# A change to a kernel

A Trainium2 kernel in raw Bass. Each change is traced through the code before it is run; then its result is given, and at the end why.

## The inputs

From the reference program:

~~~python
kernel_name = 'mk_decoder_postln_d1_seqx_r8_881c36'
~~~

The reference program's inputs, by name, type and shape:

~~~text
x: float32 [64, 128, 128]
ctx_768: float32 [64, 120, 96]
mask_BxS2_bf1: bool [64, 120]
L0_attn_Wq: float32 [128, 128]
L0_attn_Wk: float32 [128, 128]
L0_attn_Wv: float32 [128, 128]
L0_xattn_g_norm: float32 [128]
L0_xattn_null_kv: float32 [2, 64]
L0_xattn_Wq: float32 [128, 1024]
L0_xattn_Wkv: float32 [96, 2048]
L0_xattn_Wout: float32 [1024, 128]
L0_xattn_g_out: float32 [128]
L0_ffn_Wg: float32 [8, 128]
L0_ffn_W1: float32 [8, 128, 512]
L0_ffn_W2: float32 [8, 256, 128]
~~~

## The kernel

This version passes the check below. Parts that the changes do not touch are left out, as marked.

~~~python
from contextlib import ExitStack
import concourse.bass as bass
from concourse import mybir
F32 = mybir.dt.float32
F32R = mybir.dt.float32r
BF16 = mybir.dt.bfloat16
I32 = mybir.dt.int32
U8 = mybir.dt.uint8
ALU = mybir.AluOpType
ACT = mybir.ActivationFunctionType
AX_X = mybir.AxisListType.X
B, T, D = 64, 128, 128
S2, C = 120, 96
H, E = 16, 64
KEYS = S2 + 1
CA = C + 2
NULL_ROW, MASK_ROW = C, C + 1
GB = 4
NG = B // GB
HH = H // 2
HB = HH // 2
X, K2, FI = 8, 2, 256
TOKENS = B * T
CAP = int(TOKENS * K2 * 1.25 / X)
SLOTS = X * CAP
# ... lines 26 to 35 stand in the diff
    def enter(self, i, start, per):
        self.loop = (i, start, per, self.n)
    def leave(self, turns):
        i, start, per, n0 = self.loop
        assert self.n - n0 == per, (self.n - n0, per)
        self.n, self.loop = n0 + per * turns, None
    def link(self, ins):
        ins.then_inc(self.sem, 1)
        self.n += 1
        if self.loop is None:
            self.eng.wait_ge(self.sem, self.n)
        else:
            i, start, per, _ = self.loop
            self.eng.wait_ge(self.sem, i * per + (self.n - start * per))
# ... lines 50 to 52 left out
def decoder(nc, x, ctx_in, mask, wq_s, wk_s, wv_s, g_norm, null_kv, wq_c, wkv, wout, g_out, wg, w1, w2, out):
    with ExitStack() as stack:
        def sb(name, shape, dt=F32):
            return stack.enter_context(nc.sbuf_tensor(name, shape, dt))
        def pair(name):
# ... lines 58 to 65 stand in the diff
        ident = sb("ident", [128, 128])
        causal = sb("causal", [T, T])
        before = sb("before", [128, 128], BF16)
# ... lines 69 to 75 stand in the diff
        G_hi, G_lo = sb("G_hi", [D, H, CA], F32R), sb("G_lo", [D, H, CA], F32R)
        wv_aug = sb("wv_aug", [CA, H * E])
        wv_hi, wv_lo = sb("wv_hi", [CA, H * E], F32R), sb("wv_lo", [CA, H * E], F32R)
        wout_sb = sb("wout_sb", [128, H * E // 128, D])
# ... lines 80 to 85 left out
        w1_all = sb("w1_all", [D, X, 2 * FI])
        w2_all = sb("w2_all", [128, X, FI // 128, D])
# ... lines 88 to 95 left out
        r1 = sb("r1", [T, GB, D])
        st6 = sb("st6", [T, GB, 6])
        mv1 = sb("mv1", [T, GB, 2])
        rs1, rn1 = sb("rs1", [T, GB]), sb("rn1", [T, 2, GB])
        lnt = sb("lnt", [T, 3, GB])
# ... lines 101 to 106 left out
        A = sb("A", [128, H, GB, T])
# ... lines 108 to 110 left out
        P = [sb(f"P{i}", [T, H, KEYS]) for i in range(2)]
        PT = sb("PT", [KEYS, HH, T])
        total = [sb(f"total{i}", [T, HH]) for i in range(2)]
        rec = [sb(f"rec{i}", [T, HH]) for i in range(2)]
        OT = sb("OT", [128, 8, T])
# ... lines 116 to 122 stand in the diff
        eq, L2 = sb("eq", [T, GB, X]), sb("L2", [T, GB, X])
        r12 = sb("r12", [T, 2, GB])
        oh = sb("oh", [T, 2, GB, X])
        picked = sb("picked", [T, GB, X], BF16)
        dlt, ex, gate = sb("dlt", [T, GB]), sb("ex", [T, GB]), sb("gate", [T, 2, GB])
        pos, taken = sb("pos", [T, GB, X]), sb("taken", [T, X])
        at = sb("at", [T, 2, GB, X])
# ... lines 130 to 140 stand in the diff
                       sS_masked r1_done r1_var x1_done x2_done mask_col picked_done rank_read slots_done dlt_done r2_var
                       probs_done probs_normed v_kept PT_kept a_kept OT_kept
                       xT_kept sA_kept sV_kept sP_done sPT_kept x1T_kept ctxT_kept x2T_kept logits_kept ex_done
                       out_rstd x1_rstd x2_rstd x1_saved x1T_split ctxT_split scatters_sent
                       dve_chain pool_chain act_chain waited""".split():
# ... lines 146 to 154 left out
            wqT, wkT = eb("wqT", [128, 8, D]), eb("wkT", [128, 8, CA])
        xgT_hi, xgT_lo = sb("xgT_hi", [D, SG], F32R), sb("xgT_lo", [D, SG], F32R)
# ... lines 157 to 177 stand in the diff
                return True, True, True
            c = GB * g + k
# ... lines 180 to 182 left out
        def routes(g):
            return not isinstance(g, int) or 1 <= g <= NG
# ... lines 185 to 188 left out
        def all_groups(eng, group, chain=None, links=0):
# ... lines 190 to 195 left out
            if chain:
                chain.leave(NG - 3)
            group(NG - 1)
# ... lines 199 to 204 stand in the diff
        def _(sp):
            sp.dma_start(x_raw[:], x[0:GB].rearrange("b t d -> t b d")).then_inc(s["x_in"], 16)
            for dst, src in ((wq_a[:], wq_s), (wk_a[:], wk_s), (wv_self[:], wv_s)):
                sp.dma_start(dst, src).then_inc(s["self_in"], 16)
            sp.dma_start(wg_sb[:], wg).then_inc(s["self_in"], 16)
            for dst, src in ((wq_sb[:], wq_c), (wk_aug[0:C, :], wkv[:, 0:H * E])):
                sp.dma_start(dst, src).then_inc(s["cross_in"], 16)
            sp.dma_start(mask_u8[:], mask).then_inc(s["mask_in"], 16)
            sp.wait_ge(s["zero_set"], 1)
            sp.dma_start(ctx_rows[0:S2, :, 0:C], ctx_in[0:GB].rearrange("b j c -> j b c")).then_inc(s["ctx_in"], 16)
            for dst, kv in ((wk_aug, 0), (wv_aug, 1)):
                sp.dma_start(dst[NULL_ROW:NULL_ROW + 1, :].rearrange("o (h e) -> o h e", h=H),
                             null_kv[kv:kv + 1, :].unsqueeze(1).broadcast_to([1, H, E])).then_inc(s["small_in"], 16)
            sp.dma_start(g_col[:], g_norm.rearrange("(d o) -> d o", o=1)).then_inc(s["small_in"], 16)
# ... lines 219 to 227 stand in the diff
            sp.dma_start(x_raw[:], x[GB:2 * GB].rearrange("b t d -> t b d")).then_inc(s["x_in"], 16)
            def group(g):
                def batches(dram, i):
                    part = dram[i * GB:(i + 1) * GB] if isinstance(i, int) else dram[bass.ds(i * GB, GB)]
                    return part.rearrange("b j c -> j b c")
                if more(g):
                    sp.wait_ge(s["ctxT_done"], g + 1)
                    sp.dma_start(ctx_rows[0:S2, :, 0:C], batches(ctx_in, g + 1)).then_inc(s["ctx_in"], 16)
                if routes(g):
# ... lines 237 to 243 stand in the diff
            group(0)
            group(1)
            with sp.Fori(2, NG - 2) as g:
                group(g)
            group(NG - 2)
# ... lines 249 to 273 stand in the diff
            out_rows = out.rearrange("b t d -> (b t) d")
            def token_pair(i):
                for u in range(2):
                    t = 2 * i + u
# ... lines 278 to 283 stand in the diff
                token_pair(i)
            for t in (NG - 2, NG - 1):
                sp.wait_ge(s["out_ready"], t + 1)
# ... lines 287 to 293 stand in the diff
            chain.link(pool.memset(ident[:], 0.0))
            pool.affine_select(out=ident[:], in_=ident[:], pattern=[[-1, 128]], compare_op=ALU.not_equal,
                               fill=1.0, base=0, channel_multiplier=1).then_inc(s["ident_set"], 1)
            pool.wait_ge(s["ident_set"], 1)
# ... lines 298 to 300 left out
            null_mark = ctx_rows[:, :, NULL_ROW:NULL_ROW + 1]
            chain.link(pool.affine_select(out=null_mark, in_=null_mark, pattern=[[0, GB], [0, 1]], compare_op=ALU.not_equal,
# ... lines 303 to 308 stand in the diff
            for t in (before, ones_b):
                chain.link(pool.memset(t[:], 1.0))
# ... lines 311 to 319 left out
            def rsqrt(dst, var, plus):
                alone(pool)
                chain.link(pool.tensor_scalar(plus, var, EPS, None, ALU.add))
                return pool.tensor_tensor(dst, plus, neg_half[:, 0:dst.shape[1]], ALU.pow)
            def self_norm(g):
# ... lines 325 to 329 left out
                rsqrt(rn1[:, 1, :], lnt[:, 2, :], lnt[:, 0, :]).then_inc(s["x1_rstd"], 1)
            def split(hi, lo, whole, done):
                alone(pool)
                chain.link(pool.tensor_copy(hi, whole))
# ... lines 334 to 340 stand in the diff
                part = P[par][:, HH * half:HH * (half + 1), :]
                pool.tensor_tensor(part, part, rec[half][:].unsqueeze(2).broadcast_to([T, HH, KEYS]),
                                   ALU.mult).then_inc(s["probs_normed"], 1)
            def scatter(b):
# ... lines 345 to 351 stand in the diff
                    c, p, q = live(g, k)
# ... lines 353 to 355 left out
                    if q:
                        pool.wait_ge(s["out_var"], GB * g + (k - 1))
                        rsqrt(rs_o[:], mv_o[:, 1:2], lne_o[:]).then_inc(s["out_rstd"], 1)
# ... lines 359 to 365 left out
                    if k == 1 and routes(g):
                        pool.wait_ge(s["r2_var"], g)
                        rsqrt(rs2[:], mv2[:, :, 1], lne2[:]).then_inc(s["x2_rstd"], 1)
                    if k == 1 and (not isinstance(g, int) or g < NG):
                        if routes(g):
                            pool.wait_ge(s["r2_done"], GB * g)
                        alone(pool)
# ... lines 373 to 427 stand in the diff
                return nc.scalar.activation(dst, src, ACT.Copy, **kw)
            def self_xT(g):
                act.wait_ge(s["xT_done"], g + 1)
                copy(xT[:].rearrange("p b t -> p (b t)"), ps_w[:, F, :]).then_inc(s["xT_kept"], 1)
            def self_AV(g):
                act.wait_ge(s["sA_done"], g + 1)
                copy(sA[:].rearrange("p b t -> p (b t)"), ps_w[:, F, :]).then_inc(s["sA_kept"], 1)
                act.wait_ge(s["sV_done"], g + 1)
                copy(sV[:].rearrange("p b t -> p (b t)"), ps_w[:, W, :]).then_inc(s["sV_kept"], 1)
# ... lines 437 to 451 left out
            def keep_A(g, heads):
                for h in heads:
                    act.wait_ge(s["a_done"], g * H + (h + 1))
                    nc.scalar.activation(A[:CA, h].rearrange("p b t -> p (b t)"), ps_w[:CA, bank_of(h), :], ACT.Identity,
                                         bias=row_bias[:, 0:1]).then_inc(s["a_kept"], 1)
# ... lines 457 to 472 left out
            def exp_half(cnt, k, half):
                act.wait_ge(s["shifted_done"], cnt + (half + 1))
                nc.scalar.activation(P[k % 2][:, HH * half:HH * (half + 1), :].rearrange("p h j -> p (h j)"),
                                     shifted[half][:].rearrange("p b h j -> p (b h j)"), ACT.Exp,
                                     scale=(rn1[:, 0, k:k + 1])).then_inc(s["probs_done"], 1)
# ... lines 478 to 534 left out
            all_groups(act, group)
# ... lines 536 to 541 stand in the diff
                    act.wait_ge(s["inp_done"], t + 1)
                    if not isinstance(t, int) or t >= 1:
                        act.wait_ge(s["hid_done"], t)
# ... lines 545 to 569 stand in the diff
            chain.link(v.tensor_copy(mask_f[:], mask_u8[:]))
            v.tensor_scalar(mask_f[:], mask_f[:], 1.0, -MASKED, ALU.subtract, ALU.mult).then_inc(s["setup_mask"], 1)
            dve.wait_ge(s["setup_T"], 4)
            chain.link(v.tensor_copy(maskT[:], ps_s[:S2, 1, 128:128 + B]))
# ... lines 574 to 580 stand in the diff
                chain.link(v.tensor_tensor(sS[:], ps_w[:, F, :].rearrange("p (b t) -> p b t", b=GB),
                                           causal[:].unsqueeze(1).broadcast_to([T, GB, T]), ALU.add))
                v.tensor_reduce(s_nmax[:], sS[:], AX_X, ALU.max, negate=True).then_inc(s["sS_masked"], 1)
            def self_residual(g):
                dve.wait_ge(s["sPV_done"], g + 1)
                dve.wait_ge(s["x_in"], g * 16 + 16)
# ... lines 587 to 614 left out
            dve.wait_ge(s["consts"], 1)
            self_mask(0)
            dve.wait_ge(s["small_in"], 16 * 5)
            for half in range(2):
                dve.wait_ge(s["setup_G"], half + 1)
                ps = ps_v if half == 0 else ps_t
                flat = shifted[0][:].rearrange("p b h j -> p (b h j)")[:, 0:HH * CA]
                whole = flat.rearrange("p (i b c) -> p b i c", b=2, c=CA)
                chain.link(v.tensor_scalar(whole, heads4(ps, D, CA), g_col[:, 0:1], float(E) ** -0.5, ALU.mult, ALU.mult))
# ... lines 624 to 638 stand in the diff
                chain.link(v.tensor_reduce(top[:], scores, AX_X, ALU.max))
                if p:
                    dve.wait_ge(s["probs_done"], cnt + (half - 1))
                v.tensor_tensor(shifted[half][:], scores, top[:].unsqueeze(3).broadcast_to([T, 2, HB, KEYS]),
                                ALU.subtract).then_inc(s["shifted_done"], 1)
            def sum_probs(m, par, half):
                dve.wait_ge(s["probs_done"], m)
                part = P[par][:, HH * half:HH * (half + 1), :]
# ... lines 647 to 649 left out
            def route_top2(g):
                dve.wait_ge(s["logits_kept"], g)
                revs = rev[:].unsqueeze(1).broadcast_to([T, GB, X])
                for j in range(2):
                    src = logits[:] if j == 0 else L2[:]
# ... lines 655 to 663 left out
            def route_ranks(g):
# ... lines 665 to 667 left out
                v.tensor_tensor(taken[:], taken[:], ranks[:, GB, :], ALU.add).then_inc(s["rank_read"], 1)
            def route_slots(g):
# ... lines 670 to 673 left out
                chain.link(v.reciprocal(gate[:, 0, :], gate[:, 0, :]))
                chain.link(v.tensor_reduce(place[:], at[:], AX_X, ALU.add))
                chain.link(v.tensor_tensor(gate[:, 1, :], ex[:], gate[:, 0, :], ALU.mult))
# ... lines 677 to 688 stand in the diff
                    cnt = 2 * GB * g + 2 * k
# ... lines 690 to 755 left out
            all_groups(dve, group, chain, DVE_LINKS)
            route_ranks(NG)
            route_slots(NG)
# ... lines 759 to 764 stand in the diff
                    dve.wait_ge(s["gates_done"], t + 1)
                    dve.wait_ge(s["gelu_done"], t + 1)
# ... lines 767 to 822 stand in the diff
            def turn(dst, src):
                rows = src.shape[0]
                return nc.tensor.transpose(dst, src, ident[:rows, :rows])
# ... lines 826 to 829 left out
            def self_xT(g):
                pe.wait_ge(s["x_in"], g * 16 + 16)
# ... lines 832 to 887 left out
            pe.wait_ge(s["cross_in"], 16 * 2)
            for j in range(8):
                last = turn(ps_v[:, j // 4, 128 * (j % 4):128 * (j % 4 + 1)], wq_sb[:, 128 * j:128 * (j + 1)])
            last.then_inc(s["setup_T"], 1)
            pe.wait_ge(s["small_in"], 16 * 5)
            for j in range(8):
                last = turn(ps_t[:, j // 4, CA * (j % 4):CA * (j % 4 + 1)], wk_aug[:, 128 * j:128 * (j + 1)])
            last.then_inc(s["setup_T"], 1)
# ... lines 896 to 901 stand in the diff
                for i in range(HB):
# ... lines 903 to 906 left out
                last.then_inc(s["setup_G"], 1)
# ... lines 908 to 930 left out
            def group(g):
                for k in range(GB):
                    c, p, q = live(g, k)
                    cnt = 2 * GB * g + 2 * k
                    done = GB * g + k
# ... lines 936 to 1025 left out
                    if k == 3 and more(g):
                        project(g + 1, range(10, H))
                        pe.wait_ge(s["a_kept"], g * H + (H + 15))
                    if k == 3 and routes(g):
# ... lines 1030 to 1033 left out
                        for b in range(GB + 1):
                            for a in range(min(b + 1, GB)):
# ... lines 1036 to 1050 stand in the diff
                pe.wait_ge(s["xg_lo_kept"], t + 1)
                if not isinstance(t, int) or t >= 1:
                    pe.wait_ge(s["hid_done"], t)
                for b in range(4):
# ... lines 1055 to 1057 left out
                    if b == 1:
                        last.then_inc(s["inp_done"], 1)
                last.then_inc(s["gates_done"], 1)
# ... lines 1061 to 1071 stand in the diff
                for u in range(2 * GPX):
                    t = 2 * GPX * i + u
                    if u % GPX == 0:
# ... lines 1075 to 1081 stand in the diff
            expert_pair(0)
            with pe.Fori(1, X // 2 - 1) as i:
# ... lines 1084 to 1091 stand in the diff
def kernel(**inputs):
    import numpy as _np
# ... lines 1094 to 1106 left out
~~~

## The check

Each version is built for the chip and then run in the instruction-level simulator with its race detector on. The run must end, and the outputs must be finite and agree with the reference within bounds. A version can fail by a data race, a semaphore race, a deadlock, NaN or inf, wrong values, a read of memory that it has not written, or a refusal by the build. The simulator fills memory that was never written with NaN and refuses most reads of bytes that still belong to an earlier tile.

## Change 1, to the kernel above

~~~diff
--- before.py
+++ after.py
@@ -26,10 +26,13 @@
 SG = 512
 GPX = CAP // SG
 MASKED = -float(2 ** 100)
-SKIP = float(2 * SLOTS)
+SKIP = 2 * SLOTS
 EPS = 1e-5
 BANK = 512
-assert CAP % SG == 0 and GPX % 2 == 1
+DW = D + 2
+FILL_ROWS = 1024
+RING = GPX
+assert CAP % SG == 0 and GPX % 2 == 1 and SKIP > TOKENS * K2
 class Chain:
     def __init__(self, eng, sem):
         self.eng, self.sem, self.n, self.loop = eng, sem, 0, None
@@ -58,8 +61,8 @@
             return stack.enter_context(nc.psum_tensor(name, [128, 2, BANK], F32))
         def sem(name):
             return stack.enter_context(nc.semaphore(name))
-        xs_d = nc.dram_tensor("routed_rows", [SLOTS, D], F32, kind="Internal").ap()
-        ys_d = nc.dram_tensor("expert_rows", [SLOTS, D], F32, kind="Internal").ap()
+        xs_d = nc.dram_tensor("routed_rows", [SLOTS, DW], F32, kind="Internal").ap()
+        ys_d = nc.dram_tensor("result_rows", [TOKENS * K2, D], F32, kind="Internal").ap()
         x2_d = nc.dram_tensor("tokens_x2", [TOKENS, D], F32, kind="Internal").ap()
         ps_s, ps_t, ps_v, ps_w = pair("ps_scores"), pair("ps_turned"), pair("ps_values"), pair("ps_work")
         W, F = 0, 1
@@ -69,7 +72,8 @@
         ones_b = sb("ones_b", [128, 128], BF16)
         rev = sb("rev", [128, X])
         neg_half = sb("neg_half", [128, GB])
-        zeros = sb("zeros", [128, 2048])
+        zeros = sb("zeros", [128, FILL_ROWS * D // 128])
+        unused = sb("unused", [128, FILL_ROWS // 128, DW])
         row_bias = sb("row_bias", [CA, 1])
         wqk = sb("wqk", [D, D])
         wv_self = sb("wv_self", [D, D])
@@ -116,7 +120,8 @@
         st_o, mv_o, rs_o, lne_o = sb("st_o", [T, 6]), sb("mv_o", [T, 2]), sb("rs_o", [T, 1]), sb("lne_o", [T, 1])
         centred = sb("centred", [T, D])
         r2, mv2, rs2, lne2 = sb("r2", [T, GB, D]), sb("mv2", [T, GB, 2]), sb("rs2", [T, GB]), sb("lne2", [T, GB])
-        x2 = sb("x2", [T, GB, D])
+        routed = sb("routed", [T, 2, GB, DW])
+        x2 = routed[:, 0, :, 0:D]
         x2T = sb("x2T", [D, GB, T])
         logits = sb("logits", [T, GB, X])
         m12 = sb("m12", [T, 2, GB])
@@ -130,11 +135,10 @@
         place, first, over = sb("place", [T, 2, GB]), sb("first", [T, 2, GB]), sb("over", [T, 2, GB])
         slot_f = sb("slot_f", [T, 2, GB])
         slot = sb("slot", [T, 2, GB], I32)
-        back_all = sb("back_all", [T, NG, 2 * GB])
-        gate_all = sb("gate_all", [T, NG, 2 * GB])
+        result_row = sb("result_row", [T, 2, GB])
         s = {}
-        for name in """self_in cross_in small_in wout_in ffn_in mask_in ident_set zero_set consts setup_T setup_Ts setup_qk setup_G setup_Gs setup_mask setup_done
-                       x_in ctx_in xs_zeroed x2_saved scattered
+        for name in """self_in cross_in small_in wout_in ffn_in mask_in ident_set unused_set rows_set token_no zero_set consts setup_T setup_Ts setup_qk setup_G setup_Gs setup_mask setup_done wv_split
+                       x_in ctx_in xs_filled ys_filled x2_saved scattered
                        scores_done v_done PT_done a_done pv_done wout_done
                        xT_done sA_done sV_done sS_done sPT_done sPV_done x1T_done ctxT_done x2T_done logits_done rank_done
                        shifted_done totals_done out_centred out_var r2_done
@@ -157,21 +161,27 @@
         w1_hi = [sb(f"w1_hi{i}", [D, 2 * FI], F32R) for i in range(2)]
         w1_lo = [sb(f"w1_lo{i}", [D, 2 * FI], F32R) for i in range(2)]
         w2_e = [sb(f"w2_e{i}", [128, 2, D]) for i in range(2)]
-        act_u = A[:, 0:2].rearrange("p h b t -> p h (b t)")
-        hid = [A[:, 2 + 2 * i:4 + 2 * i].rearrange("p h b t -> p h (b t)") for i in range(2)]
-        yg = [A[:, 6 + i] for i in range(2)]
-        xg = [A[:, 8 + i] for i in range(2)]
-        for name in """xg_in0 xg_in1 xgT_done xg_hi_kept xg_lo_kept inp_done gates_done gelu_done hid_done y_done y_kept yg_out0 yg_out1 w_split
-                       x2_back0 x2_back1 y_back0 y_back1 idx_set r3_summed r3_var r3_rstd out_ready out_saved0 out_saved1 gathers_sent""".split():
+        flat_A = A[:].rearrange("p h b t -> p (h b t)")
+        place_A = [0]
+        def in_A(*shape):
+            at, size = place_A[0], shape[0] * shape[1]
+            place_A[0] = at + size
+            assert place_A[0] <= H * GB * T
+            return flat_A[:, at:at + size].rearrange("p (r n) -> p r n", n=shape[1])
+        act_u = in_A(2, SG)
+        hid = [in_A(2, SG) for _ in range(2)]
+        yg = [in_A(4, D) for _ in range(2)]
+        xg = [in_A(4, DW) for _ in range(RING)]
+        for name in """xg_in0 xg_in1 xg_in2 xg_in3 xg_in4 w1_hi_kept xgT_done xg_hi_kept xg_lo_kept inp_done gates_done gelu_done hid_done y_done y_kept yg_out0 yg_out1 w_split
+                       x2_back0 x2_back1 y_back0 y_back1 r3_summed r3_var r3_rstd out_ready out_saved0 out_saved1""".split():
             s[name] = sem(name)
-        idx = [sb(f"idx{i}", [T, 2 * GB], I32) for i in range(2)]
         flat_P = [P[i][:].rearrange("p h j -> p (h j)") for i in range(2)]
-        yb = [flat_P[i][:, 0:2 * GB * D].rearrange("p (j b d) -> p j b d", j=2, b=GB) for i in range(2)]
+        yb = [flat_P[i][:, 0:2 * GB * D].rearrange("p (b j d) -> p b j d", j=2, b=GB) for i in range(2)]
         final = [flat_P[i][:, 2 * GB * D:3 * GB * D].rearrange("p (b d) -> p b d", b=GB) for i in range(2)]
         x2b = [shifted[i][:].rearrange("p b h j -> p (b h j)")[:, 0:GB * D].rearrange("p (b d) -> p b d", b=GB) for i in range(2)]
-        r3 = sb("r3", [T, GB, D])
-        gate_t = sb("gate_t", [T, 2 * GB])
-        mv3, rs3, lne3 = sb("mv3", [T, GB, 2]), sb("rs3", [T, GB]), sb("lne3", [T, GB])
+        r3 = [r1, r2]
+        mv3 = [mv1, mv2]
+        rs3, lne3, nb3 = [rs1, rs2], lnt[:, 0, :], [sb(f"nb3_{i}", [T, GB]) for i in range(2)]
         block = stack.enter_context(nc.Block())
         def live(g, k):
             if not isinstance(g, int):
@@ -199,6 +209,8 @@
             group(NG)
         def alone(eng):
             eng.sem_inc(s["waited"], 1)
+        def scatter_count(t, par):
+            return t * 32 + (64 - 32 * par)
         def heads4(ps, rows, width):
             return ps[:rows, :, 0:HB * width].rearrange("p b (h e) -> p b h e", h=HB)
         @block.sync
@@ -219,9 +231,11 @@
             sp.dma_start(g_out_bc[:], g_out.rearrange("(o d) -> o d", o=1).broadcast_to([T, D])).then_inc(s["small_in"], 16)
             sp.dma_start(wv_aug[0:C, :], wkv[:, H * E:2 * H * E]).then_inc(s["small_in"], 16)
             sp.dma_start(wout_sb[:], wout.rearrange("(j p) d -> p j d", p=128)).then_inc(s["wout_in"], 16)
-            rows = 2048 * 128 // D
-            for z in range(SLOTS // rows):
-                sp.dma_start(xs_d[z * rows:(z + 1) * rows].rearrange("(p r) d -> p (r d)", p=128), zeros[:]).then_inc(s["xs_zeroed"], 16)
+            sp.wait_ge(s["unused_set"], 1)
+            for dram, rows, src, done in ((xs_d, SLOTS, unused[:].rearrange("p r d -> p (r d)"), "xs_filled"),
+                                          (ys_d, TOKENS * K2, zeros[:], "ys_filled")):
+                for z in range(0, rows, FILL_ROWS):
+                    sp.dma_start(dram[z:z + FILL_ROWS].rearrange("(p r) d -> p (r d)", p=128), src).then_inc(s[done], 16)
             sp.dma_start(w1_all[:], w1.rearrange("e d f -> d e f")).then_inc(s["ffn_in"], 16)
             sp.dma_start(w2_all[:], w2.rearrange("e (i p) d -> p e i d", p=128)).then_inc(s["ffn_in"], 16)
             sp.wait_ge(s["r1_done"], 1)
@@ -237,7 +251,7 @@
                     sp.wait_ge(s["x2_done"], g)
                     at_row = (g - 1) * (GB * T)
                     rows2 = x2_d[at_row:at_row + GB * T] if isinstance(g, int) else x2_d[bass.ds(at_row, GB * T)]
-                    sp.dma_start(rows2.rearrange("(b t) d -> t b d", t=T), x2[:]).then_inc(s["x2_saved"], 16)
+                    sp.dma_start(rows2.rearrange("(b t) d -> t b d", t=T), x2).then_inc(s["x2_saved"], 16)
                 if not isinstance(g, int) or g + 2 < NG:
                     sp.wait_ge(s["r1_done"], g + 2)
                     sp.dma_start(x_raw[:], batches(x, g + 2)).then_inc(s["x_in"], 16)
@@ -249,25 +263,26 @@
             group(NG - 1)
             group(NG)
             sp.wait_ge(s["scattered"], 16 * 2 * GB * NG)
+            sp.wait_ge(s["xs_filled"], 16 * SLOTS // FILL_ROWS)
             def rows_of(dram, t):
                 part = dram[t * SG:(t + 1) * SG] if isinstance(t, int) else dram[bass.ds(t * SG, SG)]
                 return part.rearrange("(p r) d -> p r d", p=128)
             def expert_pair(i):
                 for u in range(2 * GPX):
                     t = 2 * GPX * i + u
-                    if not isinstance(t, int) or t >= 2:
-                        sp.wait_ge(s["xgT_done"], t - 1)
-                    sp.dma_start(xg[u % 2], rows_of(xs_d, t)).then_inc(s[f"xg_in{u % 2}"], 16)
-                    if not isinstance(t, int) or t >= 2:
-                        sp.wait_ge(s["y_kept"], t - 1)
-                        sp.dma_start(rows_of(ys_d, t - 2), yg[u % 2]).then_inc(s[f"yg_out{u % 2}"], 16)
+                    if not isinstance(t, int) or t >= RING:
+                        sp.wait_ge(s[f"yg_out{(u + 1) % 2}"], scatter_count(t - RING, (u + 1) % 2))
+                    sp.dma_start(xg[u % RING], rows_of(xs_d, t)).then_inc(s[f"xg_in{u % RING}"], 16)
             expert_pair(0)
             with sp.Fori(1, X // 2) as i:
                 expert_pair(i)
-            for t in (X * GPX - 2, X * GPX - 1):
-                sp.wait_ge(s["y_kept"], t + 1)
-                sp.dma_start(rows_of(ys_d, t), yg[t % 2]).then_inc(s[f"yg_out{t % 2}"], 16)
             sp.wait_ge(s["x2_saved"], 16 * NG)
+            for u in range(2):
+                sp.wait_ge(s[f"yg_out{u}"], 64 * X * GPX // 2)
+            def results_of(t):
+                rows = K2 * GB * T
+                part = ys_d[t * rows:(t + 1) * rows] if isinstance(t, int) else ys_d[bass.ds(t * rows, rows)]
+                return part.rearrange("(b t j) d -> t b j d", t=T, j=K2)
             def tokens_of(dram, t):
                 part = dram[t * GB * T:(t + 1) * GB * T] if isinstance(t, int) else dram[bass.ds(t * (GB * T), GB * T)]
                 return part.rearrange("(b t) d -> t b d", t=T)
@@ -278,6 +293,7 @@
                     if not isinstance(t, int) or t >= 2:
                         sp.wait_ge(s["out_ready"], t - 1)
                         sp.dma_start(tokens_of(out_rows, t - 2), final[u]).then_inc(s[f"out_saved{u}"], 16)
+                    sp.dma_start(yb[u], results_of(t)).then_inc(s[f"y_back{u}"], 16)
                     sp.dma_start(x2b[u], tokens_of(x2_d, t)).then_inc(s[f"x2_back{u}"], 16)
             token_pair(0)
             with sp.Fori(1, NG // 2) as i:
@@ -287,7 +303,6 @@
                 sp.dma_start(tokens_of(out_rows, t), final[t % 2]).then_inc(s[f"out_saved{t % 2}"], 16)
             for u in range(2):
                 sp.wait_ge(s[f"out_saved{u}"], 16 * NG // 2)
-                sp.wait_ge(s[f"yg_out{u}"], 16 * X * GPX // 2)
         @block.gpsimd
         def _(pool):
             chain = Chain(pool, s["pool_chain"])
@@ -303,6 +318,7 @@
                                           fill=1.0, base=-S2, channel_multiplier=1))
             chain.link(pool.memset(zeros[:], 0.0))
             chain.link(pool.memset(neg_half[:], -0.5))
+            chain.link(pool.memset(unused[:], 0.0))
             pool.memset(taken[:], 0.0).then_inc(s["zero_set"], 1)
             for t in (causal, row_bias):
                 chain.link(pool.memset(t[:], 0.0))
@@ -334,7 +350,9 @@
                 alone(pool)
                 pool.tensor_tensor(lo, whole, hi.bitcast(F32), ALU.subtract).then_inc(done, 1)
             self_norm(0)
-            pool.wait_ge(s["xs_zeroed"], 16 * (SLOTS // 2048))
+            pool.wait_ge(s["small_in"], 16 * 5)
+            split(wv_hi[:], wv_lo[:], wv_aug[:], s["wv_split"])
+            pool.wait_ge(s["xs_filled"], 16 * SLOTS // FILL_ROWS)
             def norm_probs(m, par, half):
                 pool.wait_ge(s["totals_done"], m)
                 alone(pool)
@@ -345,7 +363,7 @@
                 for j in range(2):
                     pool.indirect_dma_start(
                         out=xs_d, out_offset=bass.IndirectOffsetOnAxis(ap=slot[:, j, b:b + 1], axis=0),
-                        in_=x2[:, b, :], in_offset=None, bounds_check=SLOTS - 1,
+                        in_=routed[:, j, b, :], in_offset=None, bounds_check=SLOTS - 1,
                         oob_is_err=False).then_inc(s["scattered"], 16)
             def group(g):
                 for k in range(GB):
@@ -373,55 +391,43 @@
                         pool.tensor_copy(x1_late[:], x1[:, 1:GB, :]).then_inc(s["x1_saved"], 1)
                     if k == 2 and more(g):
                         self_norm(g + 1)
+                    if k == 3 and routes(g):
+                        pool.wait_ge(s["x2_done"], g)
+                        alone(pool)
+                        chain.link(pool.tensor_copy(routed[:, 1, :, 0:D], x2))
             all_groups(pool, group, chain, POOL_LINKS)
             pool.wait_ge(s["slots_done"], NG)
             for b in range(GB):
                 scatter(b)
+            pool.wait_ge(s["ys_filled"], 16 * TOKENS * K2 // FILL_ROWS)
             def expert_pair(i):
-                for u in range(2):
-                    e = 2 * i + u
-                    if isinstance(e, int) and e == 0:
-                        pool.wait_ge(s["ffn_in"], 16 * 2)
-                    if not isinstance(e, int) or e >= 2:
-                        pool.wait_ge(s["y_done"], GPX * e - GPX)
-                    one = (lambda t: t[:, e]) if isinstance(e, int) else (lambda t: t[:, bass.ds(e, 1)])
-                    whole = one(w1_all) if isinstance(e, int) else one(w1_all).rearrange("p o f -> p (o f)")
-                    down = one(w2_all) if isinstance(e, int) else one(w2_all).rearrange("p o i d -> p (o i) d")
+                for u in range(2 * GPX):
+                    t = 2 * GPX * i + u
+                    pool.wait_ge(s["y_kept"], t + 1)
                     alone(pool)
-                    chain.link(pool.tensor_copy(w2_e[u][:], down))
-                    split(w1_hi[u][:], w1_lo[u][:], whole, s["w_split"])
+                    for r in range(4):
+                        pool.indirect_dma_start(
+                            out=ys_d, out_offset=bass.IndirectOffsetOnAxis(ap=xg[u % RING][:, r, D:D + 1].bitcast(I32), axis=0),
+                            in_=yg[u % 2][:, r, :], in_offset=None, bounds_check=TOKENS * K2 - 1,
+                            oob_is_err=False).then_inc(s[f"yg_out{u % 2}"], 16)
             expert_pair(0)
             with pool.Fori(1, X // 2) as i:
-                chain.enter(i, 1, 4)
                 expert_pair(i)
-            chain.leave(X // 2 - 1)
-            for u in range(2):
-                pool.wait_ge(s[f"yg_out{u}"], 16 * X * GPX // 2)
-            def gather(t, u):
-                pool.wait_ge(s["idx_set"], t + 1)
-                if not isinstance(t, int) or t >= 2:
-                    pool.wait_ge(s["r3_summed"], t - 1)
-                alone(pool)
-                for b in range(GB):
-                    for j in range(2):
-                        pool.indirect_dma_start(
-                            out=yb[u][:, j, b, :], out_offset=None, in_=ys_d,
-                            in_offset=bass.IndirectOffsetOnAxis(ap=idx[u][:, j * GB + b:j * GB + b + 1], axis=0),
-                            ).then_inc(s[f"y_back{u}"], 16)
             def token_pair(i):
                 for u in range(2):
                     t = 2 * i + u
-                    if not (isinstance(t, int) and t + 1 == NG):
-                        gather(t + 1, (u + 1) % 2)
                     pool.wait_ge(s["r3_var"], t + 1)
-                    rsqrt(rs3[:], mv3[:, :, 1], lne3[:]).then_inc(s["r3_rstd"], 1)
-            gather(0, 0)
+                    if not isinstance(t, int) or t >= 2:
+                        pool.wait_ge(s["out_ready"], t - 1)
+                    chain.link(rsqrt(rs3[u][:], mv3[u][:, :, 1], lne3))
+                    chain.link(pool.tensor_tensor(nb3[u][:], mv3[u][:, :, 0], rs3[u][:], ALU.mult))
+                    alone(pool)
+                    pool.tensor_scalar(nb3[u][:], nb3[u][:], -1.0, None, ALU.mult).then_inc(s["r3_rstd"], 1)
             token_pair(0)
-            with pool.Fori(1, NG // 2 - 1) as i:
-                chain.enter(i, 1, 2)
+            with pool.Fori(1, NG // 2) as i:
+                chain.enter(i, 1, 6)
                 token_pair(i)
-            chain.leave(NG // 2 - 2)
-            token_pair(NG // 2 - 1)
+            chain.leave(NG // 2 - 1)
         @block.scalar
         def _(act):
             def copy(dst, src, **kw):
@@ -536,6 +542,10 @@
             def rows_hi(t):
                 act.wait_ge(s["xgT_done"], t + 1)
                 copy(xgT_hi[:], ps_t[:, 0, :]).then_inc(s["xg_hi_kept"], 1)
+            def weights_hi(e, par):
+                one = slice(e, e + 1) if isinstance(e, int) else bass.ds(e, 1)
+                copy(w2_e[par][:], w2_all[:, one].rearrange("p o i d -> p (o i) d"))
+                copy(w1_hi[par][:], w1_all[:, one].rearrange("p o f -> p (o f)")).then_inc(s["w1_hi_kept"], 1)
             def expert_pair(i):
                 for u in range(2 * GPX):
                     t = 2 * GPX * i + u
@@ -545,25 +555,36 @@
                     nc.scalar.activation(act_u, ps_v[:], ACT.Gelu).then_inc(s["gelu_done"], 1)
                     if not (isinstance(t, int) and t + 1 == X * GPX):
                         rows_hi(t + 1)
-                    if not isinstance(t, int) or t >= 1:
-                        keep_y(t - 1, (u - 1) % 2)
-            def keep_y(t, par):
-                act.wait_ge(s["y_done"], t + 1)
-                if not isinstance(t, int) or t >= 2:
-                    act.wait_ge(s[f"yg_out{par}"], store_count(t - 2, par))
-                copy(yg[par].rearrange("p r d -> p (r d)"), ps_s[:, 0, :]).then_inc(s["y_kept"], 1)
-            def store_count(t, par):
-                return t * 8 + (16 - 8 * par)
+                    e = 2 * i + (u // GPX + 1)
+                    if u % GPX == 1 and not (isinstance(e, int) and e == X):
+                        weights_hi(e, (u // GPX + 1) % 2)
+            act.wait_ge(s["ffn_in"], 16 * 2)
+            weights_hi(0, 0)
             rows_hi(0)
             expert_pair(0)
             with act.Fori(1, X // 2 - 1) as i:
                 expert_pair(i)
             expert_pair(X // 2 - 1)
-            keep_y(X * GPX - 1, 1)
+            def token_pair(i):
+                for u in range(2):
+                    t = 2 * i + u
+                    act.wait_ge(s["r3_rstd"], t + 1)
+                    if not isinstance(t, int) or t >= 2:
+                        act.wait_ge(s[f"out_saved{u}"], (t - 2) * 8 + (16 - 8 * u))
+                    for b in range(GB):
+                        last = nc.scalar.activation(final[u][:, b, :], r3[u][:, b, :], ACT.Identity,
+                                                    scale=rs3[u][:, b:b + 1], bias=nb3[u][:, b:b + 1])
+                    last.then_inc(s["out_ready"], 1)
+            token_pair(0)
+            with act.Fori(1, NG // 2) as i:
+                token_pair(i)
         @block.vector
         def _(dve):
             chain = Chain(dve, s["dve_chain"])
             v = nc.vector
+            dve.wait_ge(s["zero_set"], 1)
+            v.tensor_scalar(unused[:, :, D:D + 1].bitcast(I32), unused[:, :, D:D + 1], 1.0, float(SKIP), ALU.mult,
+                            ALU.add).then_inc(s["unused_set"], 1)
             dve.wait_ge(s["setup_qk"], 1)
             v.tensor_scalar(wqk[:], ps_s[:, 1, 0:D], float(D) ** -0.5, None, ALU.mult).then_inc(s["setup_done"], 1)
             dve.wait_ge(s["mask_in"], 16)
@@ -574,7 +595,6 @@
             def mask_col(g):
                 src = maskT[:, GB * g:GB * (g + 1)] if isinstance(g, int) else maskT[:, bass.ds(g * GB, GB)]
                 v.tensor_scalar(ctx_rows[0:S2, :, MASK_ROW], src, 1.0, None, ALU.mult).then_inc(s["mask_col"], 1)
-            dve.wait_ge(s["zero_set"], 1)
             mask_col(0)
             def self_mask(g):
                 dve.wait_ge(s["sS_done"], g + 1)
@@ -624,15 +644,23 @@
                 hi = G_hi[:, HH * half:HH * (half + 1), :].rearrange("p h c -> p (h c)")
                 lo = G_lo[:, HH * half:HH * (half + 1), :].rearrange("p h c -> p (h c)")
                 chain.link(v.tensor_copy(hi, flat))
-                chain.link(v.tensor_tensor(lo, flat, hi.bitcast(F32), ALU.subtract))
+                last = v.tensor_tensor(lo, flat, hi.bitcast(F32), ALU.subtract)
                 if half == 0:
+                    chain.link(last)
                     self_residual(0)
                     self_stats(0)
                     self_apply(0)
                     x1T_rest(0)
+                else:
+                    last.then_inc(s["setup_Gs"], 1)
             split_ctxT(0)
-            chain.link(v.tensor_copy(wv_hi[:], wv_aug[:]))
-            v.tensor_tensor(wv_lo[:], wv_aug[:], wv_hi[:].bitcast(F32), ALU.subtract).then_inc(s["setup_Gs"], 1)
+            dve.wait_ge(s["token_no"], 1)
+            for b in range(GB):
+                for j in range(2):
+                    last = v.tensor_scalar(result_row[:, j, b:b + 1], ps_s[:, 0, 0:1], float(K2), float(K2 * T * b + j),
+                                           ALU.mult, ALU.add)
+            last.then_inc(s["rows_set"], 1)
+            dve.wait_ge(s["rows_set"], 1)
             def shift(c, cnt, half, p):
                 dve.wait_ge(s["scores_done"], cnt + (half + 1))
                 scores = heads4(ps_s, T, KEYS)
@@ -677,12 +705,11 @@
                 v.tensor_scalar(first[:], r12[:], -float(CAP), float(X * CAP), ALU.mult, ALU.add)
                 chain.link(v.tensor_scalar(over[:], place[:], float(CAP), None, ALU.is_ge))
                 chain.link(v.tensor_tensor(slot_f[:], first[:], place[:], ALU.add))
-                v.scalar_tensor_tensor(slot[:], over[:], SKIP, slot_f[:], ALU.mult, ALU.add).then_inc(s["slots_done"], 1)
-                dst = (lambda t: t[:, g - 1, :].rearrange("p (j b) -> p j b", j=2)) if isinstance(g, int) else \
-                    (lambda t: t[:, bass.ds(g - 1, 1), :].rearrange("p o (j b) -> p (o j) b", j=2))
-                chain.link(v.scalar_tensor_tensor(dst(back_all), place[:], float(CAP - 1), first[:], ALU.min, ALU.add))
-                chain.link(v.tensor_scalar(over[:], over[:], -1.0, 1.0, ALU.mult, ALU.add))
-                chain.link(v.tensor_tensor(dst(gate_all), over[:], gate[:], ALU.mult))
+                v.tensor_scalar(routed[:, :, :, D + 1], gate[:], 1.0, None, ALU.mult)
+                v.tensor_scalar(routed[:, :, :, D].bitcast(I32), result_row[:], 1.0, None, ALU.mult)
+                v.scalar_tensor_tensor(slot[:], over[:], float(SKIP), slot_f[:], ALU.mult, ALU.add).then_inc(s["slots_done"], 1)
+                dve.wait_ge(s["slots_done"], g)
+                chain.link(v.tensor_scalar(result_row[:], result_row[:], float(K2 * GB * T), None, ALU.add))
             def group(g):
                 for k in range(GB):
                     c, p, q = live(g, k)
@@ -759,6 +786,18 @@
             def rows_lo(t):
                 dve.wait_ge(s["xg_hi_kept"], t + 1)
                 v.tensor_tensor(xgT_lo[:], ps_t[:, 0, :], xgT_hi[:].bitcast(F32), ALU.subtract).then_inc(s["xg_lo_kept"], 1)
+            def weights_lo(e, par):
+                dve.wait_ge(s["w1_hi_kept"], e + 1)
+                alone(dve)
+                one = slice(e, e + 1) if isinstance(e, int) else bass.ds(e, 1)
+                v.tensor_tensor(w1_lo[par][:], w1_all[:, one].rearrange("p o f -> p (o f)"), w1_hi[par][:].bitcast(F32),
+                                ALU.subtract).then_inc(s["w_split"], 1)
+            def keep_y(t, u):
+                dve.wait_ge(s["y_done"], t + 1)
+                if not isinstance(t, int) or t >= 2:
+                    dve.wait_ge(s[f"yg_out{u % 2}"], scatter_count(t - 2, u % 2))
+                v.tensor_tensor(yg[u % 2], ps_s[:, u % 2, :].rearrange("p (r d) -> p r d", r=4),
+                                xg[u % RING][:, :, D + 1:D + 2].broadcast_to([128, 4, D]), ALU.mult).then_inc(s["y_kept"], 1)
             def expert_pair(i):
                 for u in range(2 * GPX):
                     t = 2 * GPX * i + u
@@ -767,56 +806,40 @@
                     v.tensor_tensor(hid[u % 2], act_u, ps_w[:], ALU.mult).then_inc(s["hid_done"], 1)
                     if not (isinstance(t, int) and t + 1 == X * GPX):
                         rows_lo(t + 1)
+                    e = 2 * i + (u // GPX + 1)
+                    if u % GPX == 1 and not (isinstance(e, int) and e == X):
+                        weights_lo(e, (u // GPX + 1) % 2)
+                    if not isinstance(t, int) or t >= 1:
+                        keep_y(t - 1, (u - 1) % (2 * GPX))
+            weights_lo(0, 0)
             rows_lo(0)
             expert_pair(0)
             with dve.Fori(1, X // 2 - 1) as i:
                 expert_pair(i)
             expert_pair(X // 2 - 1)
-            def set_idx(t, u):
-                src = (lambda a: a[:, t, :]) if isinstance(t, int) else (lambda a: a[:, bass.ds(t, 1), :].rearrange("p o n -> p (o n)"))
-                if not isinstance(t, int) or t >= 2:
-                    dve.wait_ge(s[f"y_back{u}"], back_count(t - 2, u))
-                v.tensor_scalar(idx[u][:], src(back_all), 1.0, None, ALU.mult).then_inc(s["idx_set"], 1)
-            def back_count(t, u):
-                return t * (8 * GB * 2) + (16 * 2 * GB - 8 * GB * 2 * u)
-            set_idx(0, 0)
+            keep_y(X * GPX - 1, 2 * GPX - 1)
             def token_pair(i):
                 for u in range(2):
                     t = 2 * i + u
-                    if not (isinstance(t, int) and t + 1 >= NG):
-                        set_idx(t + 1, (u + 1) % 2)
-                    gates = gate_all[:, t, :] if isinstance(t, int) else gate_all[:, bass.ds(t, 1), :].rearrange("p o n -> p (o n)")
-                    chain.link(v.tensor_scalar(gate_t[:], gates, 1.0, None, ALU.mult))
-                    dve.wait_ge(s[f"y_back{u}"], back_count(t, u))
+                    dve.wait_ge(s[f"y_back{u}"], t * 8 + (16 - 8 * u))
                     dve.wait_ge(s[f"x2_back{u}"], t * 8 + (16 - 8 * u))
-                    for j in range(2):
-                        for b in range(GB):
-                            last = v.scalar_tensor_tensor(r3[:, b, :], yb[u][:, j, b, :], gate_t[:, j * GB + b:j * GB + b + 1],
-                                                          (x2b[u] if j == 0 else r3)[:, b, :], ALU.mult, ALU.add)
-                        if j == 0:
-                            chain.link(last)
-                    last.then_inc(s["r3_summed"], 1)
+                    if not isinstance(t, int) or t >= 2:
+                        dve.wait_ge(s["out_ready"], t - 1)
+                    chain.link(v.tensor_tensor(r3[u][:], x2b[u], yb[u][:, :, 0, :], ALU.add))
+                    v.tensor_tensor(r3[u][:], r3[u][:], yb[u][:, :, 1, :], ALU.add).then_inc(s["r3_summed"], 1)
                     dve.wait_ge(s["r3_summed"], t + 1)
                     for b in range(GB):
-                        last = v.bn_stats(st6[:, b, :], r3[:, b, :])
+                        last = v.bn_stats(st6[:, b, :], r3[u][:, b, :])
                     chain.link(last)
                     alone(dve)
                     for b in range(GB):
-                        last = v.bn_aggr(mv3[:, b, :], st6[:, b, :])
+                        last = v.bn_aggr(mv3[u][:, b, :], st6[:, b, :])
                     last.then_inc(s["r3_var"], 1)
-                    dve.wait_ge(s["r3_rstd"], t + 1)
-                    if not isinstance(t, int) or t >= 2:
-                        dve.wait_ge(s[f"out_saved{u}"], (t - 2) * 8 + (16 - 8 * u))
-                    for b in range(GB):
-                        last = v.tensor_scalar(final[u][:, b, :], r3[:, b, :], mv3[:, b, 0:1], rs3[:, b:b + 1],
-                                               ALU.subtract, ALU.mult)
-                    last.then_inc(s["out_ready"], 1)
             token_pair(0)
-            with dve.Fori(1, NG // 2 - 1) as i:
-                chain.enter(i, 1, 6)
+            with dve.Fori(1, NG // 2) as i:
+                chain.enter(i, 1, 4)
                 token_pair(i)
-            chain.leave(NG // 2 - 2)
-            token_pair(NG // 2 - 1)
+            chain.leave(NG // 2 - 1)
         @block.tensor
         def _(pe):
             mm = nc.tensor.matmul
@@ -896,6 +919,8 @@
             self_S(0)
             pe.wait_ge(s["setup_mask"], 1)
             turn(ps_s[:S2, 1, 128:128 + B], mask_f[:]).then_inc(s["setup_T"], 1)
+            pe.wait_ge(s["consts"], 1)
+            mm(ps_s[:, 0, 0:1], before[:], ones_b[:, 0:1], start=True, stop=True).then_inc(s["token_no"], 1)
             pe.wait_ge(s["setup_Ts"], 3)
             for half in range(2):
                 ps = ps_v if half == 0 else ps_t
@@ -1036,15 +1061,19 @@
                                 last = mm(ranks[:, X * b:X * (b + 1)], (before if a == b else ones_b)[:], picked[:, a, :],
                                           start=(a == 0), stop=(a == min(b, GB - 1)))
                         last.then_inc(s["rank_done"], 1)
-            pe.wait_ge(s["consts"], 1)
+            pe.wait_ge(s["wv_split"], 1)
+            pe.wait_ge(s["rows_set"], 1)
             pe.wait_ge(s["wout_in"], 16)
             all_groups(pe, group)
-            def turn_rows(t, u):
-                pe.wait_ge(s[f"xg_in{u % 2}"], t * 8 + (16 - 8 * (u % 2)))
+            def load_count(i, u):
+                return i * (16 * 2) + 16 * (u // RING + 1)
+            def turn_rows(i, u):
+                t = 2 * GPX * i + u
+                pe.wait_ge(s[f"xg_in{u % RING}"], load_count(i, u))
                 if not isinstance(t, int) or t >= 1:
                     pe.wait_ge(s["xg_lo_kept"], t)
                 for r in range(4):
-                    last = turn(ps_t[:, 0, 128 * r:128 * (r + 1)], xg[u % 2][:, r, :])
+                    last = turn(ps_t[:, 0, 128 * r:128 * (r + 1)], xg[u % RING][:, r, 0:D])
                 last.then_inc(s["xgT_done"], 1)
             def up(t, u):
                 e = u // GPX
@@ -1061,11 +1090,11 @@
             def down(t, u):
                 e = u // GPX
                 pe.wait_ge(s["hid_done"], t + 1)
-                if not isinstance(t, int) or t >= 1:
-                    pe.wait_ge(s["y_kept"], t)
+                if not isinstance(t, int) or t >= 2:
+                    pe.wait_ge(s["y_kept"], t - 1)
                 for r in range(4):
                     for j in range(2):
-                        last = mm(ps_s[:, 0, D * r:D * (r + 1)], hid[u % 2][:, j, 128 * r:128 * (r + 1)], w2_e[e][:, j, :],
+                        last = mm(ps_s[:, u % 2, D * r:D * (r + 1)], hid[u % 2][:, j, 128 * r:128 * (r + 1)], w2_e[e][:, j, :],
                                   start=(j == 0), stop=(j == 1))
                 last.then_inc(s["y_done"], 1)
             def expert_pair(i):
@@ -1075,7 +1104,7 @@
                         pe.wait_ge(s["w_split"], 2 * i + (u // GPX + 1))
                     up(t, u)
                     if not (isinstance(t, int) and t + 1 == X * GPX):
-                        turn_rows(t + 1, (u + 1) % (2 * GPX))
+                        turn_rows(i + (u + 1) // (2 * GPX), (u + 1) % (2 * GPX))
                     if not isinstance(t, int) or t >= 1:
                         down(t - 1, (u - 1) % (2 * GPX))
             turn_rows(0, 0)
@@ -1084,8 +1113,8 @@
                 expert_pair(i)
             expert_pair(X // 2 - 1)
             down(X * GPX - 1, 2 * GPX - 1)
-POOL_LINKS = 10
-DVE_LINKS = 53
+POOL_LINKS = 11
+DVE_LINKS = 51
 _INS = ["x", "ctx_768", "mask_BxS2_bf1", "L0_attn_Wq", "L0_attn_Wk", "L0_attn_Wv", "L0_xattn_g_norm",
         "L0_xattn_null_kv", "L0_xattn_Wq", "L0_xattn_Wkv", "L0_xattn_Wout", "L0_xattn_g_out",
         "L0_ffn_Wg", "L0_ffn_W1", "L0_ffn_W2"]
~~~

### Trace

1. Hunks in order.
 - Constants: SKIP is an int, with DW, FILL_ROWS, RING and an assert.
 - DRAM: `xs_d` rows become 130 wide; `ys_d` is now [16384, 128].
 - SBUF: `zeros` shrinks; `unused`, `routed` (with `x2` a view of it), `result_row` and `nb3` are new; back_all, gate_all, idx, r3 and gate_t go.
 - Semaphores are renamed or added. The A carve-up is redone, with a five-deep `xg`.
 - SP: fills, ring loads, and plain loads of `yb`.
 - Pool: wv split, copy into `routed[:, 1]`, result scatters, nb3.
 - ACT: weights_hi and the final normalisation.
 - DVE: fill marker, row numbers, route_slots, weights_lo, keep_y.
 - PE: token numbers, ring waits, two ps_s banks. POOL_LINKS is 11 and DVE_LINKS 51.

2. Constants. CAP = 8192*2*1.25/8 = 2560, GPX = 5, SLOTS = 20480, NG = 16, SKIP = 40960 > 16384. Fills: 20480/1024 = 20 DMAs, and the wait is 320. For ys, 16 DMAs and a wait of 256. Source widths are 8*130 = 1040 and 1024, matching `unused` and `zeros`.

3. Is `unused` ready for the fill? Pool memsets it through chain.link before `taken` raises zero_set. DVE waits zero_set, writes column D as int32 40960 and raises unused_set, on which SP waits. Column D+1 stays 0. Pool's early part needs nothing from DVE before zero_set, so no cycle forms.

4. Token numbers. `mm(ps_s[:, 0, 0:1], before[:], ones_b[:, 0:1])` sums the strict mask, giving t on partition t if `before` is the exclusive mask that the ranks use. PE waits consts first. It writes bank 0 while DVE reads maskT in bank 1, so the banks differ. DVE raises rows_set after its reads, and PE waits on it before all_groups. Lines 908 to 930, between, are left out; nothing printed puts another user in bank 0 there. The value is 2t + 256b + j, which matches `"(b t j) d -> t b j d"` with T = 128; each group adds 1024.

5. wv split. Pool waits small_in 80: two null rows, g_col, g_out_bc and wv_aug make five DMAs, all issued before the fills. `split` links hi before lo and raises wv_split, for which PE waits before all_groups. setup_Gs now follows the second G half; its lo subtraction carries the increment, and DVE in-order work covers the preceding half. A use of wv_hi in the omitted PE lines cannot be seen.

6. Routing. In route_slots the gate and row-number writes precede the slot write that carries slots_done, on the same DVE queue. The in-place add of result_row waits slots_done g and is linked, so the next group's read is covered. Links: three removed, one added, 53 - 3 + 1 = 51. Pool: 10 + 1 = 11.

7. Can the copy into `routed[:, 1]` overrun an earlier scatter? It waits x2_done g. DVE's x2 write must follow the scatters of g-1, since they read x2 in both versions (that wait is in omitted lines). The link completes before Pool issues scatter g, and that scatter's completion then guards the next write. The copy touches columns 0 to 127, DVE's late writes only 128 and 129: disjoint bytes.

8. A carve-up: 1024 + 2048 + 1024 + 5*520 = 6696 of 8192. Net SBUF growth is about -4096 + 4160 + 2112 - 1024 - 2048, negative. The xg loads wait for all scatters, hence for routing of the last group.

9. Ring counts. load_count: t=0 gives 16, t=5 (u=5) 32, t=10 (i=1, u=0) 48 on xg_in0. scatter_count: t=0 64, t=1 64, t=2 128. SP at t=5 waits yg_out0 ((5+1)%2 = 0) at 64, load t-5 = 0. Could scatter 2 fill that count before scatter 0 is finished? Scatter 2 needs y_kept 3, and keep_y(2) waits yg_out0 64. So no foreign increment can meet the wait. Middle trip t=12: yg_out1 waits scatter_count(7,1) = 224+32 = 256, four scatters sets (1,3,5,7), correct. Last: 64*20 = 1280.

10. Deadlock in the pipeline? PE order is up(t), turn_rows(t+1), down(t-1). turn_rows(t+1) needs load t+1, so scatter t-4, so keep_y(t-4), which DVE ran at t-3. down(t) needs y_kept t-1, keep_y(t-2), from DVE iteration t-1, before anything it blocks. The chain always points backwards.

11. ps_s banks. down(t) writes bank t%2 after keep_y(t-2); DVE reads the other bank meanwhile. keep_y has one PSUM tensor and one SBUF broadcast [128,4,128], legal on VectorE. Row r of partition p is the same slot in xg, yg and the index column, since the transposes and down both use column 128r+p.

12. Weight buffers. ACT at u=1 writes buffer 1 for expert 2i+1; its old user's last read is down(10i-1). ACT has just waited xgT_done 10i+3, raised by turn_rows(10i+2), issued after down(10i-1), and the Trainium skill's TensorE page has matmuls complete in order. At u=6, down(10i+4) precedes turn_rows(10i+7) likewise. DVE's weights_lo waits w1_hi_kept e+1, then w_split reaches e+1, which PE asks. e=8 is skipped.

13. Result scatters. Pool waits y_kept t+1 and ys_filled 256. Empty slots carry 40960, above bound 16383, and are skipped; dropped tokens keep the zero fill. Live indices are unique, as the skill's DMA page demands of a scatter. Integers stored in fp32 bytes travel through plain copies only, and both ends are bitcast.

14. Token phase. y_back: t=0 16, t=2 32, t=1 16. SP reloads yb[u] after out_ready t-1, which follows DVE's sum of t-2. r3[u] and mv3[u] are rewritten after out_ready t-1; rs3[u] and nb3[u] too. `lne3` is only Pool's. Links: Pool 3 per tile, 6 per trip; DVE 2 per tile, 4 per trip; both leave 7 trips. ACT computes x*rstd - mean*rstd, and waits out_saved 16 at t=2, u=0. The final area 1024 to 1536 misses yb.

15. Weighing. No printed line yields a fault. The riskiest new access is the xg ring reload over the index column that a scatter reads, closed by `sp.wait_ge(s[f"yg_out{(u + 1) % 2}"], scatter_count(t - RING, (u + 1) % 2))` together with keep_y's own wait. Remaining doubt lies in the omitted PE setup lines near ps_s bank 0 and wv_hi. The forecast is a pass.

Verdict before the run: it passes the check (chance of passing: 79 in 100).

### Result

The version passed the check.

## Why change 1 passed

A near version failed with a data race:

~~~text
PsumBankConflict: PSUM bank conflict (core 0): DVE READ(ps_scores) and the earlier PE WRITE(ps_scores) both use PSUM bank 1, partitions 0-31, and nothing orders them: the earlier instruction is PE instruction #35 and engine DVE is only synchronized with PE instructions through #34.
Prior Instruction I-3766 :  PE Matmult wait:S[consts]>=1 out=[dt.float32@ps_scores_set+512:[[1024, 128], [1, 1]]] in=[dt.bfloat16@ones_b_set:[[128, 128], [1, 1]], dt.bfloat16@before_set:[[128, 128], [1, 128]]] start_tensor_calc=True stop_tensor_calc=True tile_size=(128, 128) tile_position=(0, 0)  update:S[token_no]++1
[cut]
~~~

From that version to this one:

~~~diff
--- before.py
+++ after.py
@@ -658,5 +658,5 @@
             for b in range(GB):
                 for j in range(2):
-                    last = v.tensor_scalar(result_row[:, j, b:b + 1], ps_s[:, 1, 0:1], float(K2), float(K2 * T * b + j),
+                    last = v.tensor_scalar(result_row[:, j, b:b + 1], ps_s[:, 0, 0:1], float(K2), float(K2 * T * b + j),
                                            ALU.mult, ALU.add)
             last.then_inc(s["rows_set"], 1)
@@ -921,5 +921,5 @@
             turn(ps_s[:S2, 1, 128:128 + B], mask_f[:]).then_inc(s["setup_T"], 1)
             pe.wait_ge(s["consts"], 1)
-            mm(ps_s[:, 1, 0:1], before[:], ones_b[:, 0:1], start=True, stop=True).then_inc(s["token_no"], 1)
+            mm(ps_s[:, 0, 0:1], before[:], ones_b[:, 0:1], start=True, stop=True).then_inc(s["token_no"], 1)
             pe.wait_ge(s["setup_Ts"], 3)
             for half in range(2):
~~~

The token-number matmul is the easiest place to break. PE issues `turn(ps_s[:S2, 1, 128:128 + B], mask_f[:]).then_inc(s["setup_T"], 1)` and then, after only a `consts` wait, `mm(ps_s[:, 0, 0:1], before[:], ones_b[:, 0:1], start=True, stop=True)`. DVE, after `dve.wait_ge(s["setup_T"], 4)`, copies `ps_s[:S2, 1, 128:128 + B]` into `maskT`. Nothing makes the matmul wait for that copy. The columns differ, but the rule in the message and on the Trainium skill's PSUM page goes by bank and 32-partition quadrant, so only the index 0 keeps the two apart.

The near version has index 1 in both the matmul and the read into `result_row`. Its message shows PE instruction #35, the matmul that updates `token_no`, writing bank 1, and a DVE read of `ps_scores` synchronized with PE only through #34. The DVE instruction is cut from the message. It is likely the `maskT` copy: #34 would be the mask transpose, and the `result_row` read waits for `token_no`. In bank 0 the matmul's result is still ordered with its reader by `token_no`, and PE waits for `rows_set` before `all_groups`.

The trace in hindsight. The forecast was right. Step 4 decided the place where the near version fails: it set the matmul in bank 0 against the `maskT` read in bank 1 and saw that the banks differ. Step 15 ranked the `xg` ring reload as riskiest; its closing wait recounts correctly, with 256 at t=12. Steps 4, 5, 7 and 15 leaned partly on left-out lines: other users of `ps_s` bank 0, uses of `wv_hi`, and the wait before the `x2` write. The pass settles those doubts for the checker; no run on a chip is shown. No second fault was named.

To carry over. When a setup matmul is added to a PSUM pair that another engine still reads, compare its bank and 32-partition quadrants, not its columns, with every read that no semaphore places before the matmul.
